# A change to a kernel

A Trainium2 kernel in Tile. Each change is traced through the code before it is run; then its result is given, and at the end why.

## The inputs

The reference program's inputs, by name, type and shape:

~~~text
x: float32 [8, 112, 512]
ctx_2048: float32 [8, 375, 512]
L0_attn_W_K: float32 [16, 128, 512]
L0_attn_W_Q: float32 [16, 128, 512]
L0_attn_W_V: float32 [16, 128, 512]
L0_attn_W_O: float32 [512, 2048]
L0_xattn_Wq: float32 [512, 512]
L0_xattn_Wk: float32 [512, 512]
L0_xattn_Wv: float32 [512, 512]
L0_ffn_gate_w: float32 [8, 512]
L0_ffn_expert_gate: float32 [8, 352, 512]
L0_ffn_expert_up: float32 [8, 352, 512]
L0_ffn_expert_down: float32 [8, 512, 352]
L0_ffn_shared_gate: float32 [704, 512]
L0_ffn_shared_up: float32 [704, 512]
L0_ffn_shared_down: float32 [512, 704]
~~~

## The kernel

This version passes the check below.

~~~python
from contextlib import ExitStack
import concourse.bass as bass
import concourse.tile as tile
from concourse import mybir
from concourse._compat import with_exitstack
F32 = mybir.dt.float32
I32 = mybir.dt.int32
AF = mybir.ActivationFunctionType
ALU = mybir.AluOpType
AX = mybir.AxisListType
P = 128
B, S, D = 8, 112, 512
NT = B * S
TT = NT // P
SP = P - S
ND = D // P
HALF = NT // 2
H, DH = 16, 128
GH = 4
NG = H // GH
M, MC = 375, 125
NM = M // MC
XH, XD = 32, 16
GW = 32
VW = 32
E, TOPK, FF = 8, 2, 352
FCH = ((0, 128), (128, 128), (256, 96))
SH = 704
SL = 128
NS = (NT * TOPK - E) // SL + E
LN_EPS, RMS_EPS = 1e-5, 1e-6
C_ID = 0
C_MASK = C_ID + P
C_TRI = C_MASK + S
C_EO = C_TRI + E * E
C_UP = C_EO + 2
C_STEP = C_UP + P
C_INC = C_STEP + TT
C_TILE = C_INC + E * E
C_SUM = C_TILE + NS
C_END = C_SUM + E
def seq(ap, b):
    if b:
        return ap[..., (b - 1) * P : (b - 1) * P + S]
    axes = " ".join("abcd"[: len(ap.shape) - 1])
    return ap.rearrange(f"{axes} (t i) -> {axes} t i", t=TT)[..., S:]
def like_seq(ap, b):
    if b:
        return ap
    axes = " ".join("abcd"[: len(ap.shape) - 1])
    return ap.rearrange(f"{axes} (t i) -> {axes} t i", t=TT)
@with_exitstack
def decoder_layer(
    ctx: ExitStack, tc: tile.TileContext, x, ctxT, wqk, wv_all, wo, wx, wgate, wsgu, wsd, wegu, wed_a, wed_b, consts, out
):
    nc = tc.nc
    PSUM = bass.MemoryType.PSUM
    cpool = ctx.enter_context(tc.tile_pool(name="const", bufs=1))
    dpool = ctx.enter_context(tc.tile_pool(name="dram", bufs=1, space=bass.MemoryType.DRAM))
    xpool = ctx.enter_context(tc.tile_pool(name="resid", bufs=1))
    xn3pool = ctx.enter_context(tc.tile_pool(name="normed3", bufs=1))
    lnpool = ctx.enter_context(tc.tile_pool(name="ln", bufs=2))
    wpool = ctx.enter_context(tc.tile_pool(name="weights", bufs=3))
    mm = ctx.enter_context(tc.tile_pool(name="mm", bufs=4, space=PSUM))
    sc = ctx.enter_context(tc.tile_pool(name="sc", bufs=4, space=PSUM))
    attention = ctx.enter_context(ExitStack())
    xnpool = attention.enter_context(tc.tile_pool(name="normed", bufs=1))
    ctxpool = attention.enter_context(tc.tile_pool(name="ctx", bufs=2))
    cst = cpool.tile([P, C_END], F32, name="cst")
    ident = cst[:, C_ID : C_ID + P]
    mask = cst[:S, C_MASK : C_MASK + S]
    tri = cst[:, C_TRI : C_TRI + E * E]
    eps_ln = cpool.tile([P, 1], F32, name="eps_ln")
    nc.vector.memset(eps_ln, LN_EPS)
    eps_rms = cpool.tile([P, 1], F32, name="eps_rms")
    nc.vector.memset(eps_rms, RMS_EPS)
    xs = []
    for t in range(TT):
        r = xpool.tile([P, D], F32, name=f"x{t}")
        (nc.scalar if t % 2 else nc.sync).dma_start(out=r, in_=x[t * P : (t + 1) * P, :])
        xs.append(r)
    nc.gpsimd.dma_start(out=cst, in_=consts)
    gw = cpool.tile([P, ND, GW], F32, name="gw")
    ones = cpool.tile([P, P], F32, name="ones")
    nc.vector.memset(ones, 1.0)
    zeros = cpool.tile([P, D], F32, name="zeros")
    nc.gpsimd.memset(zeros, 0.0)
    slots = dpool.tile([NS * SL, D], F32, name="slots")
    routed = dpool.tile([NS * SL, D], F32, name="routed")
    def psum(pool, name):
        return pool.tile([P, 512], F32, tag=pool.name, name=name)
    def load_w(pool, src, name):
        t = pool.tile([P, 4, 512], F32, tag="w", name=name)
        nc.sync.dma_start(out=t, in_=src)
        return t
    def load_ctx(b):
        t = ctxpool.tile([P, ND, M], F32, name=f"ctx{b}", tag="ctx")
        with tc.issue_after(first_weights):
            nc.sync.dma_start(out=t, in_=ctxT[b])
        return t
    def ln_begin(name):
        return lnpool.tile([P, TT, 2], F32, tag="mv", name=f"mv_{name}")
    def ln_stats(mv, t):
        st = lnpool.tile([P, 6], F32, tag="st", name="st")
        nc.vector.bn_stats(st, xs[t])
        nc.vector.bn_aggr(mv[:, t, :], st)
    def ln_rstd(mv, lo, hi):
        rs = lnpool.tile([P, TT], F32, tag="rs", name="rs")
        nc.scalar.activation(rs[:, lo:hi], mv[:, lo:hi, 1], AF.Sqrt, bias=eps_ln)
        nc.vector.reciprocal(rs[:, lo:hi], rs[:, lo:hi])
        return rs
    def ln_normed(mv, rs, t):
        xn = lnpool.tile([P, D], F32, tag="xn", name="xn")
        nc.vector.tensor_scalar(xn, xs[t], mv[:, t, 0:1], rs[:, t : t + 1], ALU.subtract, ALU.mult)
        return xn
    def ln_apply(mv, rs, t, xnT):
        xn = ln_normed(mv, rs, t)
        pt = psum(mm, "ln_t")
        for c in range(ND):
            nc.tensor.transpose(pt[:, c * P : (c + 1) * P], xn[:, c * P : (c + 1) * P], ident)
        nc.scalar.copy(xnT[:, :, t * P : (t + 1) * P], pt.rearrange("p (c s) -> p c s", c=ND))
    xn1 = xnpool.tile([P, ND, NT], F32, tag="xnT", name="xn1")
    mv1 = ln_begin("1")
    def norm1(lo, hi):
        for t in range(lo, hi):
            ln_stats(mv1, t)
        return [ln_rstd(mv1, lo, hi)] * (hi - lo)
    rs1 = norm1(0, 2) + norm1(2, 4)
    for t in range(4):
        ln_apply(mv1, rs1[t], t, xn1)
    mv2 = ln_begin("2")
    with ExitStack() as sa:
        wvpool = sa.enter_context(tc.tile_pool(name="weights_vo", bufs=3))
        qkp = sa.enter_context(tc.tile_pool(name="qk", bufs=1))
        vp = sa.enter_context(tc.tile_pool(name="v", bufs=TT))
        v0p = sa.enter_context(tc.tile_pool(name="v0", bufs=2))
        sp = sa.enter_context(tc.tile_pool(name="soft", bufs=3))
        zp = sa.enter_context(tc.tile_pool(name="z", bufs=1))
        def softmax(b, qT, kT, q0):
            ps = psum(sc, "s")
            for h in range(GH):
                nc.tensor.matmul(
                    like_seq(ps[:S, h * S : (h + 1) * S], b),
                    qT[:, h, (b - 1) * P : (b - 1) * P + S] if b else q0[:, h, :],
                    seq(kT[:, h, :], b),
                    start=True,
                    stop=True,
                )
            s = sp.tile([S, GH, S], F32, tag="s", name="s", bufs=5)
            nc.vector.tensor_tensor(
                s,
                ps[:S, : GH * S].rearrange("q (h p) -> q h p", h=GH),
                mask[:, None, :].to_broadcast([S, GH, S]),
                ALU.add,
            )
            mx = sp.tile([S, GH], F32, tag="mx", name="mx")
            nc.vector.tensor_reduce(mx, s, AX.X, ALU.max)
            nc.vector.tensor_tensor(s, s, mx[:, :, None].to_broadcast([S, GH, S]), ALU.subtract)
            nc.scalar.activation(s, s, AF.Exp, scale=float(DH) ** -0.5)
            sm = sp.tile([S, GH], F32, tag="sm", name="sm")
            nc.vector.tensor_reduce(sm, s, AX.X, ALU.add)
            nc.vector.reciprocal(sm, sm)
            nc.gpsimd.tensor_tensor(s, s, sm[:, :, None].to_broadcast([S, GH, S]), ALU.mult)
            return s
        def turn(s):
            pt = psum(sc, "pT")
            for h in range(GH):
                nc.tensor.transpose(pt[:S, h * S : (h + 1) * S], s[:, h, :], ident[:S, :S])
            sT = sp.tile([S, GH, S], F32, tag="sT", name="sT")
            nc.scalar.copy(sT, pt[:S, : GH * S].rearrange("p (h q) -> p h q", h=GH))
            return sT
        def weighted(b, sT, v, zT):
            pz = psum(sc, "z")
            for h in range(GH):
                nc.tensor.matmul(
                    pz[:, h * S : (h + 1) * S],
                    v[:S, h * DH : (h + 1) * DH],
                    sT[:, h, :],
                    start=True,
                    stop=True,
                )
            nc.vector.tensor_copy(
                seq(zT, b), like_seq(pz[:, : GH * S].rearrange("p (h q) -> p h q", h=GH), b)
            )
        for g in range(NG):
            if g == 0:
                wq, wk = (wpool.tile([P, 4, 512], F32, tag="w", name=f"w{i}_0") for i in range(2))
                for h in range(GH):
                    for i, w in enumerate((wq, wk)):
                        nc.sync.dma_start(out=w[:, h, :], in_=wqk[i, g][:, h, :])
            else:
                wq, wk = (load_w(wpool, wqk[i, g], f"w{i}_{g}") for i in range(2))
            wv = load_w(wvpool, wv_all[g], f"w2_{g}")
            wog = wvpool.tile([P, 4, 512], F32, tag="w", name=f"wo_{g}")
            load = nc.sync.dma_start(out=wog, in_=wo[g])
            if g == 0:
                first_weights = load.ins
                with tc.issue_after(first_weights):
                    nc.sync.dma_start(out=gw, in_=wgate)
                    nc.sync.dma_start(
                        out=slots.rearrange("(j p) d -> p j d", p=P),
                        in_=zeros[:, None, :].to_broadcast([P, NS, D]),
                    )
            qT = qkp.tile([P, GH, NT], F32, tag="qT", name="qT")
            kT = qkp.tile([P, GH, NT], F32, tag="kT", name="kT")
            zT = zp.tile([P, GH, NT], F32, tag="zT", name="zT")
            for half in range(2):
                cols = bass.ds(half * HALF, HALF)
                for h in range(GH):
                    if g == 0 and half == 0 and h == 1:
                        rs1 = norm1(4, TT)
                        for t in range(4, TT):
                            ln_apply(mv1, rs1[t - 4], t, xn1)
                    for w, dst, copy in ((wq, qT, nc.scalar.copy), (wk, kT, nc.vector.tensor_copy)):
                        ps = psum(mm, "qk")
                        for c in range(ND):
                            nc.tensor.matmul(
                                ps[:, :HALF],
                                w[:, h, c * P : (c + 1) * P],
                                xn1[:, c, cols],
                                start=(c == 0),
                                stop=(c == ND - 1),
                            )
                        copy(dst[:, h, cols], ps[:, :HALF])
            soft, turned, vals = {}, {}, {}
            vals[0] = v0p.tile([S, GH * DH], F32, tag="v0", name="v0")
            def value(t):
                ps = psum(mm, "v")
                for c in range(ND):
                    nc.tensor.matmul(
                        ps, xn1[:, c, t * P : (t + 1) * P], wv[:, c, :], start=(c == 0), stop=(c == ND - 1)
                    )
                vals[t + 1] = vp.tile([P, GH * DH], F32, tag="v", name="v")
                nc.scalar.copy(vals[t + 1], ps)
                nc.sync.dma_start(out=vals[0][t * SP : (t + 1) * SP, :], in_=vals[t + 1][S:, :])
            def project_o(t):
                ps = psum(mm, "o")
                for h in range(GH):
                    nc.tensor.matmul(
                        ps,
                        zT[:, h, t * P : (t + 1) * P],
                        wog[:, h, :],
                        start=(h == 0),
                        stop=(h == GH - 1),
                    )
                nc.vector.tensor_tensor(xs[t], ps, xs[t], ALU.add)
                if g == NG - 1:
                    ln_stats(mv2, t)
            q0 = vp.tile([P, GH, S], F32, tag="q0", name="q0", bufs=1)
            nc.gpsimd.tensor_copy(like_seq(q0, 0), seq(qT, 0))
            for i, b in enumerate((1, 0, 2, 3, 4)):
                soft[b] = softmax(b, qT, kT, q0)
                value(i)
            for i in (5, 6):
                value(i)
            for b in (1, 0):
                turned[b] = turn(soft.pop(b))
            for b in range(1, B):
                if b + 4 < B:
                    soft[b + 4] = softmax(b + 4, qT, kT, q0)
                if b + 1 < B:
                    turned[b + 1] = turn(soft.pop(b + 1))
                weighted(b, turned.pop(b), vals.pop(b), zT)
                if b == 2:
                    weighted(0, turned.pop(0), vals.pop(0), zT)
                elif b > 2:
                    project_o(b - 3)
            project_o(TT - 2)
            project_o(TT - 1)
    mv3 = ln_begin("3")
    xn2 = xnpool.tile([P, ND, NT], F32, tag="xnT", name="xn2")
    xn3 = xn3pool.tile([P, ND, NT], F32, name="xn3")
    with ExitStack() as xa:
        kvp = xa.enter_context(tc.tile_pool(name="kv", bufs=2))
        v1p = xa.enter_context(tc.tile_pool(name="v1", bufs=1))
        krp = xa.enter_context(tc.tile_pool(name="kraw", bufs=1))
        qp = xa.enter_context(tc.tile_pool(name="xq", bufs=2))
        qtp = xa.enter_context(tc.tile_pool(name="xqT", bufs=2))
        ep = xa.enter_context(tc.tile_pool(name="exp", bufs=5))
        otp = xa.enter_context(tc.tile_pool(name="oT", bufs=2))
        o0p = xa.enter_context(tc.tile_pool(name="oT0", bufs=1))
        op = xa.enter_context(tc.tile_pool(name="xo", bufs=2))
        wxk, wxv, wxq = (load_w(wpool, wx[i], f"wx{i}") for i in range(3))
        ctxs = {0: load_ctx(0)}
        rawk, rawq, keys, queries, turned = {}, {}, {}, {}, {}
        values = [v1p.tile([MC, NM, XH, VW], F32, name=f"v1_{i}") for i in range(2)]
        for v in values:
            nc.gpsimd.memset(v[:, :, :, XD:], 0.0)
            nc.gpsimd.memset(v[:, :, :, XD : XD + 1], 1.0)
        def head_squares(ps, n, dst, sums):
            nc.scalar.copy(dst, ps[:n, :])
            sq = krp.tile([P, 512], F32, tag="sq", name="sq", bufs=2)
            nc.gpsimd.tensor_tensor(sq[:n], dst, dst, ALU.mult)
            nc.vector.tensor_reduce(sums, sq[:n].rearrange("p (h d) -> p h d", h=XH), AX.X, ALU.add)
        def rms_scale(t):
            nc.scalar.activation(t, t, AF.Sqrt, bias=eps_rms[: t.shape[0]], scale=1.0 / XD)
            nc.vector.reciprocal(t, t)
        def project_k(b, m):
            if m == 0:
                rawk[b] = (
                    krp.tile([MC, NM, 512], F32, tag="kraw", name="kraw"),
                    krp.tile([MC, NM, XH], F32, tag="kss", name="kss"),
                )
            k, ss = rawk[b]
            ps = psum(mm, "k")
            for c in range(ND):
                nc.tensor.matmul(
                    ps[:MC, :],
                    ctxs[b][:, c, m * MC : (m + 1) * MC],
                    wxk[:, c, :],
                    start=(c == 0),
                    stop=(c == ND - 1),
                )
            head_squares(ps, MC, k[:, m, :], ss[:, m, :])
        def project_v(b, m):
            ps = psum(mm, "xv")
            for c in range(ND):
                nc.tensor.matmul(
                    ps[:MC, :],
                    ctxs[b][:, c, m * MC : (m + 1) * MC],
                    wxv[:, c, :],
                    start=(c == 0),
                    stop=(c == ND - 1),
                )
            nc.vector.tensor_copy(
                values[b % 2][:, m, :, :XD], ps[:MC, :].rearrange("p (h d) -> p h d", h=XH)
            )
        def project_q(t):
            q = qp.tile([P, 512], F32, tag="q", name="q")
            ss = qp.tile([P, XH], F32, tag="qss", name="qss")
            ps = psum(mm, "q")
            for c in range(ND):
                nc.tensor.matmul(
                    ps,
                    xn2[:, c, t * P : (t + 1) * P],
                    wxq[:, c, :],
                    start=(c == 0),
                    stop=(c == ND - 1),
                )
            head_squares(ps, P, q, ss)
            rawq[t] = (q, ss)
        def normed_q(t):
            q, qss = rawq.pop(t)
            rms_scale(qss)
            q3 = q.rearrange("p (h d) -> p h d", h=XH)
            nc.vector.tensor_tensor(q3, q3, qss[:, :, None].to_broadcast([P, XH, XD]), ALU.mult)
            pt = psum(mm, "qT")
            for c in range(ND):
                nc.tensor.transpose(pt[:, c * P : (c + 1) * P], q[:, c * P : (c + 1) * P], ident)
            nc.scalar.copy(xn2[:, :, t * P : (t + 1) * P], pt.rearrange("p (c s) -> p c s", c=ND))
        def spread_q(b):
            queries[b] = qtp.tile([P, ND, 2, S], F32, tag="qT2", name="qT2")
            for e in range(2):
                nc.vector.tensor_scalar(
                    like_seq(queries[b][:, :, e, :], b),
                    seq(xn2, b),
                    cst[:, C_EO + e : C_EO + e + 1],
                    None,
                    ALU.mult,
                )
        def normed_k(b):
            k, kss = rawk.pop(b)
            rms_scale(kss.rearrange("p m h -> p (m h)"))
            keys[b] = kvp.tile([P, ND, M], F32, tag="kT2", name="kT2")
            for m in range(NM):
                k3 = k[:, m, :].rearrange("p (h d) -> p h d", h=XH)
                nc.vector.tensor_tensor(
                    k3, k3, kss[:, m, :, None].to_broadcast([MC, XH, XD]), ALU.mult
                )
                pt = psum(mm, "kT")
                for c in range(ND):
                    nc.tensor.transpose(
                        pt[:, c * MC : (c + 1) * MC], k[:, m, c * P : (c + 1) * P], ident[:MC, :MC]
                    )
                nc.scalar.copy(
                    keys[b][:, :, m * MC : (m + 1) * MC],
                    pt[:, : ND * MC].rearrange("p (c s) -> p c s", c=ND),
                )
        def exp_scores(b, cp, m):
            e = ep.tile([MC, 2, 4, 2, S], F32, tag="e", name="e")
            strips = [psum(sc, f"xs{j}") for j in range(4)]
            for ci in range(2):
                for j in range(4):
                    rows = slice(32 * j, 32 * j + 32)
                    nc.tensor.matmul(
                        strips[j][:MC, ci * 2 * S : (ci + 1) * 2 * S],
                        keys[b][rows, 2 * cp + ci, m * MC : (m + 1) * MC],
                        queries[b][rows, 2 * cp + ci, :, :],
                        start=True,
                        stop=True,
                    )
            for j in range(4):
                nc.scalar.activation(
                    e[:, :, j, :, :].rearrange("p c e s -> p c (e s)"),
                    strips[j][:MC, : 4 * S].rearrange("p (c f) -> p c f", c=2),
                    AF.Exp,
                    scale=float(XD) ** -0.5,
                )
            return e
        def weigh(b, cp, es):
            ps = psum(mm, "pv")
            v = values[b % 2]
            for g in range(4):
                for m in range(NM):
                    for j in range(4):
                        h = 4 * g + j
                        nc.tensor.matmul(
                            ps[VW * j : VW * (j + 1), g * S : (g + 1) * S],
                            v[:, m, 16 * cp + h, :],
                            es[m][:, h // 8, (h % 8) // 2, h % 2, :],
                            start=(m == 0),
                            stop=(m == NM - 1),
                        )
            if cp == 0:
                if b == 0:
                    turned[0] = o0p.tile([P, 2, 4, S], F32, name="oT0")
                else:
                    turned[b] = otp.tile([P, 2, 4, P], F32, tag="oT", name="oT")
                    nc.gpsimd.tensor_copy(
                        turned[b][:, :, :, S:], turned[0][:, :, :, (b - 1) * SP : b * SP]
                    )
            nc.vector.tensor_copy(
                turned[b][:, cp, :, :S], ps[:, : 4 * S].rearrange("p (g s) -> p g s", g=4)
            )
        def attend(t):
            oT = turned.pop(t + 1)
            for cp in range(2):
                ps = psum(mm, "o_t")
                for g in range(4):
                    nc.tensor.transpose(ps[:, g * P : (g + 1) * P], oT[:, cp, g, :], ident)
                o = ps.rearrange("p (h d) -> p h d", h=16)
                r = op.tile([P, 16, 1], F32, tag="r", name="r")
                nc.vector.reciprocal(r, o[:, :, XD : XD + 1])
                w = op.tile([P, 16, XD], F32, tag="t", name="t")
                nc.vector.tensor_tensor(w, o[:, :, :XD], r.to_broadcast([P, 16, XD]), ALU.mult)
                half = xs[t][:, cp * 256 : (cp + 1) * 256]
                nc.gpsimd.tensor_tensor(half, half, w.rearrange("p h d -> p (h d)"), ALU.add)
            ln_stats(mv3, t)
        for m in range(NM):
            project_k(0, m)
        for lo, hi in ((0, 4), (4, TT)):
            rs2 = ln_rstd(mv2, lo, hi)
            for t in range(lo, hi):
                ln_apply(mv2, rs2, t, xn2)
                if t >= 1:
                    project_q(t - 1)
                if t >= 2:
                    normed_q(t - 2)
        project_q(TT - 1)
        normed_q(TT - 2)
        project_v(0, 0)
        normed_k(0)
        project_v(0, 1)
        normed_q(TT - 1)
        spread_q(0)
        project_v(0, 2)
        pending = None
        for b in range(B):
            for cp in range(2):
                es = []
                for m in range(NM):
                    es.append(exp_scores(b, cp, m))
                    if m == 0 and pending is not None:
                        weigh(*pending)
                    if m == 1 and cp == 0 and b >= 2:
                        attend(b - 2)
                    if b + 1 < B:
                        if cp == 0:
                            if m == 0:
                                ctxs[b + 1] = load_ctx(b + 1)
                            project_k(b + 1, m)
                        else:
                            project_v(b + 1, m)
                pending = (b, cp, es)
            if b + 1 < B:
                spread_q(b + 1)
                if b == 5:
                    rs3 = ln_rstd(mv3, 0, 4)
                normed_k(b + 1)
                if b == 5:
                    for t in range(4):
                        ln_apply(mv3, rs3, t, xn3)
        weigh(*pending)
        attend(TT - 1)
    attention.close()
    with ExitStack() as ff:
        ep = ff.enter_context(tc.tile_pool(name="experts", bufs=1))
        shp = ff.enter_context(tc.tile_pool(name="shared", bufs=1))
        gp = ff.enter_context(tc.tile_pool(name="silu", bufs=2))
        rp = ff.enter_context(tc.tile_pool(name="route", bufs=1))
        tp = ff.enter_context(tc.tile_pool(name="slot", bufs=2))
        hidden = shp.tile([P, 6, NT], F32, name="hidden")
        wex = ep.tile([P, E, ND, 2 * FF], F32, name="wex")
        def load_shared(i):
            w = load_w(wpool, wsgu[i], f"sw{i}")
            return w.rearrange("p c (i k f) -> p c i k f", i=2, k=2)
        def shared_chunk(i, half, w):
            cols = bass.ds(half * HALF, HALF)
            both = []
            for k, pool in ((0, mm), (1, sc))[: 2 if i < 5 else 1]:
                ps = psum(pool, "gu")
                for c in range(ND):
                    nc.tensor.matmul(
                        ps[:, :HALF], w[:, c, i % 2, k, :], xn3[:, c, cols], start=(c == 0), stop=(c == ND - 1)
                    )
                both.append(ps[:, :HALF])
            n = P
            if i == 5:
                n = P // 2
                both = [both[0][:n], both[0][n:]]
            g = gp.tile([P, HALF], F32, tag="g", name="g")
            nc.scalar.activation(g[:n], both[0], AF.Silu)
            nc.vector.tensor_tensor(hidden[:n, i, cols], g[:n], both[1], ALU.mult)
        def route():
            part = rp.tile([P, NT], F32, name="part")
            for half, copy in ((0, nc.scalar.copy), (1, nc.vector.tensor_copy)):
                cols = bass.ds(half * HALF, HALF)
                pl = psum(mm, "lgT")
                for c in range(ND):
                    nc.tensor.matmul(
                        pl[GW * c : GW * (c + 1), :HALF], gw[:, c, :], xn3[:, c, cols], start=True, stop=True
                    )
                copy(part[:, cols], pl[:, :HALF])
            ps = psum(mm, "lg")
            for t in range(TT):
                nc.tensor.matmul(
                    ps[:, t * E : (t + 1) * E],
                    part[:, t * P : (t + 1) * P],
                    cst[:, C_SUM : C_SUM + E],
                    start=True,
                    stop=True,
                )
            red = rp.tile([P, TT], F32, name="red")
            p = rp.tile([P, TT, E], F32, name="prob")
            lg = ps[:, : TT * E].rearrange("p (b e) -> p b e", b=TT)
            full = [P, TT, E, E]
            def per_token(t):
                return t[:, :, None].to_broadcast([P, TT, E])
            nc.vector.tensor_reduce(red, lg, AX.X, ALU.max)
            nc.vector.tensor_tensor(p, lg, per_token(red), ALU.subtract)
            nc.scalar.activation(p, p, AF.Exp)
            tot = rp.tile([P, TT], F32, name="tot")
            nc.vector.tensor_reduce(tot, p, AX.X, ALU.add)
            nc.vector.reciprocal(tot, tot)
            nc.vector.tensor_tensor(p, p, per_token(tot), ALU.mult)
            other = p[:, :, None, :].to_broadcast(full)
            own = p[:, :, :, None].to_broadcast(full)
            above = rp.tile(full, F32, name="above")
            equal = rp.tile(full, F32, name="equal")
            nc.vector.tensor_tensor(above, other, own, ALU.is_gt)
            nc.vector.tensor_tensor(equal, other, own, ALU.is_equal)
            flat = equal.rearrange("p b i j -> p b (i j)")
            nc.vector.tensor_tensor(flat, flat, tri[:, None, :].to_broadcast([P, TT, E * E]), ALU.mult)
            nc.vector.tensor_tensor(above, above, equal, ALU.add)
            rank = rp.tile([P, TT, E], F32, name="rank")
            nc.vector.tensor_reduce(rank, above, AX.X, ALU.add)
            chosen = rp.tile([P, TT, E], F32, name="chosen")
            nc.vector.tensor_scalar(chosen, rank, float(TOPK), None, ALU.is_lt)
            before = psum(mm, "before")
            count = psum(mm, "count")
            c2 = chosen.rearrange("p b e -> p (b e)")
            nc.tensor.matmul(before[:, : TT * E], cst[:, C_UP : C_UP + P], c2, start=True, stop=True)
            nc.tensor.matmul(count[:, : TT * E], ones, c2, start=True, stop=True)
            run = rp.tile([P, TT + 1, E], F32, name="run")
            nc.vector.memset(run[:, 0, :], 0.0)
            for t in range(TT):
                nc.vector.tensor_tensor(run[:, t + 1, :], run[:, t, :], count[:, t * E : (t + 1) * E], ALU.add)
            steps = rp.tile([P, E, TT], F32, name="steps")
            nc.vector.tensor_tensor(
                steps,
                run[:, TT, :, None].to_broadcast([P, E, TT]),
                cst[:, None, C_STEP : C_STEP + TT].to_broadcast([P, E, TT]),
                ALU.is_gt,
            )
            tiles = rp.tile([P, E], F32, name="tiles")
            nc.vector.tensor_reduce(tiles, steps, AX.X, ALU.add)
            sums = rp.tile([P, E, E], F32, name="sums")
            nc.vector.tensor_tensor(
                sums,
                tiles[:, None, :].to_broadcast([P, E, E]),
                cst[:, C_INC : C_INC + E * E].rearrange("p (i j) -> p i j", i=E),
                ALU.mult,
            )
            ends = rp.tile([P, E], F32, name="ends")
            nc.vector.tensor_reduce(ends, sums, AX.X, ALU.add)
            first = rp.tile([P, E], F32, name="first")
            nc.vector.tensor_tensor(first, ends, tiles, ALU.subtract)
            slot = rp.tile([P, TT, E], F32, name="slot")
            nc.vector.tensor_tensor(
                slot, before[:, : TT * E].rearrange("p (b e) -> p b e", b=TT), run[:, :TT, :], ALU.add
            )
            nc.vector.scalar_tensor_tensor(
                slot, first[:, None, :].to_broadcast([P, TT, E]), float(SL), slot, ALU.mult, ALU.add
            )
            at = rp.tile([P, TOPK, TT], I32, name="at")
            share = rp.tile([P, TOPK, TT], F32, name="share")
            for k in range(TOPK):
                mine = rp.tile([P, TT, E], F32, name=f"mine{k}")
                nc.vector.scalar_tensor_tensor(mine, rank, float(k), slot, ALU.is_equal, ALU.mult)
                nc.vector.tensor_reduce(red, mine, AX.X, ALU.add)
                nc.vector.tensor_copy(at[:, k, :], red)
            for t in range(TT):
                scatter(t, at)
            past = rp.tile([1, NS, E], F32, name="past")
            nc.vector.tensor_tensor(
                past,
                ends[:1, None, :].to_broadcast([1, NS, E]),
                cst[:1, C_TILE : C_TILE + NS, None].to_broadcast([1, NS, E]),
                ALU.is_le,
            )
            of = rp.tile([1, NS], F32, name="of")
            nc.vector.tensor_reduce(of, past, AX.X, ALU.add)
            expert = rp.tile([1, NS], I32, name="expert")
            nc.vector.tensor_scalar(expert, of, float(E - 1), None, ALU.min)
            for k in range(TOPK):
                mine = rp.tile([P, TT, E], F32, name=f"prob{k}")
                nc.vector.scalar_tensor_tensor(mine, rank, float(k), p, ALU.is_equal, ALU.mult)
                nc.vector.tensor_reduce(share[:, k, :], mine, AX.X, ALU.add)
            nc.vector.tensor_tensor(tot, share[:, 0, :], share[:, 1, :], ALU.add)
            nc.vector.tensor_scalar(tot, tot, 1e-20, None, ALU.add)
            nc.vector.reciprocal(tot, tot)
            nc.vector.tensor_tensor(share, share, tot[:, None, :].to_broadcast([P, TOPK, TT]), ALU.mult)
            return at, share, expert
        scattered = []
        rows = []
        def normed_row(t):
            pool, tag = ((tp, "xt"), (tp, "y"), (lnpool, "xn"))[t // 2 % 3]
            r = pool.tile([P, D], F32, tag=tag, name=f"row{t}")
            nc.gpsimd.tensor_scalar(
                r, xs[t], mv3[:, t, 0:1], rs3s[t][:, t : t + 1], ALU.subtract, ALU.mult
            )
            rows.append(r)
        def scatter(t, at):
            if t >= 6:
                normed_row(t)
            for k in range(TOPK):
                i = nc.gpsimd.indirect_dma_start(
                    out=slots,
                    out_offset=bass.IndirectOffsetOnAxis(ap=at[:, k, t : t + 1], axis=0),
                    in_=rows[t],
                    in_offset=None,
                )
                for other in scattered:
                    tc.declare_no_dep(i.ins, other.ins, reason="no two rows have the same slot")
                scattered.append(i)
        def fetch(j, expert):
            xt = tp.tile([SL, D], F32, tag="xt", name="xt")
            nc.sync.dma_start(out=xt, in_=slots[j * SL : (j + 1) * SL, :])
            e = nc.sync.value_load(expert[:1, j : j + 1], min_val=0, max_val=E - 1)
            wd = wpool.tile([P, 4, 512], F32, tag="w", name="wd")
            nc.sync.dma_start(out=wd[:, 0:2, :], in_=wed_a[bass.ds(e, 1)].rearrange("o p c d -> (o p) c d"))
            nc.sync.dma_start(
                out=wd[: FCH[2][1], 2, :], in_=wed_b[bass.ds(e, 1)].rearrange("o p d -> (o p) d")
            )
            pt = psum(mm, "xt_t")
            for c in range(ND):
                nc.tensor.transpose(pt[:, c * SL : (c + 1) * SL], xt[:, c * P : (c + 1) * P], ident)
            xT = tp.tile([P, ND, SL], F32, tag="xT", name="xT")
            nc.scalar.copy(xT, pt.rearrange("p (c s) -> p c s", c=ND))
            return xT, wd
        def gate_up(j, xT, expert):
            e = nc.tensor.value_load(expert[:1, j : j + 1], min_val=0, max_val=E - 1)
            gu = [psum(sc, "gate"), psum(sc, "up")]
            for c in range(ND):
                for k in range(2):
                    nc.tensor.matmul(
                        gu[k][:, :FF],
                        xT[:, c, :],
                        wex[:, bass.ds(e, 1), c, k * FF : (k + 1) * FF].rearrange("p o f -> p (o f)"),
                        start=(c == 0),
                        stop=(c == ND - 1),
                    )
            g = tp.tile([SL, FF], F32, tag="sg", name="sg")
            nc.scalar.activation(g, gu[0][:, :FF], AF.Silu)
            h = tp.tile([SL, FF], F32, tag="sh", name="sh")
            nc.vector.tensor_tensor(h, g, gu[1][:, :FF], ALU.mult)
            return h
        def down(j, h, wd):
            pt = psum(mm, "h_t")
            hT = tp.tile([P, 3, SL], F32, tag="hT", name="hT")
            for i, (f0, fn) in enumerate(FCH):
                nc.tensor.transpose(pt[:fn, i * SL : (i + 1) * SL], h[:, f0 : f0 + fn], ident)
            nc.vector.tensor_copy(hT[:, :2, :], pt[:, : 2 * SL].rearrange("p (c s) -> p c s", c=2))
            nc.vector.tensor_copy(hT[: FCH[2][1], 2, :], pt[: FCH[2][1], 2 * SL : 3 * SL])
            ps = psum(mm, "y")
            for i, (_, fn) in enumerate(FCH):
                nc.tensor.matmul(
                    ps, hT[:fn, i, :], wd[:fn, i, :], start=(i == 0), stop=(i == len(FCH) - 1)
                )
            y = tp.tile([SL, D], F32, tag="y", name="y")
            nc.scalar.copy(y, ps)
            nc.sync.dma_start(out=routed[j * SL : (j + 1) * SL, :], in_=y)
        def finish(t, at, share):
            got = []
            for k in range(TOPK):
                r = tp.tile([P, D], F32, tag=("xt", "y")[k], name=f"got{k}")
                nc.gpsimd.indirect_dma_start(
                    out=r,
                    out_offset=None,
                    in_=routed,
                    in_offset=bass.IndirectOffsetOnAxis(ap=at[:, k, t : t + 1], axis=0),
                )
                got.append(r)
            ps = psum(mm, "ys")
            for i in range(6):
                n = P if i < 5 else P // 2
                nc.tensor.matmul(
                    ps, hidden[:n, i, t * P : (t + 1) * P], wsd_t[i // 3][:n, i % 3, :], start=(i == 0), stop=(i == 5)
                )
            nc.vector.tensor_tensor(xs[t], ps, xs[t], ALU.add)
            for k in range(TOPK):
                nc.vector.scalar_tensor_tensor(
                    xs[t], got[k], share[:, k, t : t + 1], xs[t], ALU.mult, ALU.add
                )
            nc.sync.dma_start(out=out[t * P : (t + 1) * P, :], in_=xs[t])
        sw = [load_shared(i) for i in range(3)]
        for e in range(E):
            nc.sync.dma_start(out=wex[:, e], in_=wegu[e])
        rs3b = ln_rstd(mv3, 4, TT)
        rs3s = [rs3] * 4 + [rs3b] * (TT - 4)
        shared_chunk(0, 0, sw[0])
        for t in range(4, TT):
            ln_apply(mv3, rs3b, t, xn3)
        for t in range(6):
            normed_row(t)
        shared_chunk(1, 0, sw[0])
        at, share, expert = route()
        for i, half in ((0, 1), (1, 1), *((i, half) for i in range(2, 6) for half in range(2))):
            shared_chunk(i, half, sw[i // 2])
        ready = {0: fetch(0, expert)}
        h = {}
        for j in range(NS + 1):
            if j + 1 < NS:
                ready[j + 1] = fetch(j + 1, expert)
            if j < NS:
                h[j] = gate_up(j, ready[j][0], expert)
            if j >= 1:
                down(j - 1, h.pop(j - 1), ready.pop(j - 1)[1])
        wsd_t = []
        for i in range(2):
            w = wpool.tile([P, 4, 512], F32, tag="w", name=f"wsd{i}")
            nc.sync.dma_start(out=w[:, :3, :], in_=wsd[:, 3 * i : 3 * i + 3, :])
            wsd_t.append(w)
        for t in range(TT):
            finish(t, at, share)
def _constants():
    import numpy as np
    c = np.zeros((P, C_END), np.float32)
    c[:, C_ID : C_ID + P] = np.eye(P)
    c[:S, C_MASK : C_MASK + S] = np.where(np.tril(np.ones((S, S))) > 0, 0.0, -1e10)
    c[:, C_TRI : C_TRI + E * E] = np.tril(np.ones((E, E)), -1).reshape(-1)
    c[:, C_EO] = (np.arange(P) // XD) % 2 == 0
    c[:, C_EO + 1] = (np.arange(P) // XD) % 2 == 1
    c[:, C_UP : C_UP + P] = np.triu(np.ones((P, P)), 1)
    c[:, C_STEP : C_STEP + TT] = SL * np.arange(TT)
    c[:, C_INC : C_INC + E * E] = np.tril(np.ones((E, E))).reshape(-1)
    c[:, C_TILE : C_TILE + NS] = np.arange(NS)
    c[:, C_SUM : C_SUM + E] = np.arange(P)[:, None] % GW == np.arange(E)
    return c
def kernel(**inputs):
    import numpy as np
    import concourse.bacc as bacc
    from concourse.bass_utils import run_bass_kernel_spmd
    a = {k: np.asarray(v) for k, v in inputs.items()}
    def rows_first(w):
        w = np.swapaxes(w, -1, -2)
        w = w.reshape(*w.shape[:-2], -1, P, w.shape[-1])
        return np.swapaxes(w, -3, -2)
    qkv = np.stack([a[f"L0_attn_W_{n}"].reshape(NG, GH * DH, D) for n in "QKV"])
    wo = a["L0_attn_W_O"].reshape(D, NG, GH * DH).transpose(1, 0, 2)
    kv = np.concatenate([a["L0_xattn_Wk"], a["L0_xattn_Wv"]], axis=0)
    wx = np.stack([kv[0::2], kv[1::2], a["L0_xattn_Wq"]])
    sg, su = (a[f"L0_ffn_shared_{n}"] for n in ("gate", "up"))
    sgu = np.stack([sg[:640].reshape(5, P, D), su[:640].reshape(5, P, D)], axis=1).reshape(10 * P, D)
    sgu = np.concatenate([sgu, sg[640:], su[640:], np.zeros((P, D), np.float32)]).reshape(3, 4 * P, D)
    sd = np.zeros((6 * P, D), np.float32)
    sd[:SH] = a["L0_ffn_shared_down"].T
    egu = np.concatenate([a["L0_ffn_expert_gate"], a["L0_ffn_expert_up"]], axis=1)
    ed = a["L0_ffn_expert_down"].transpose(0, 2, 1)
    arrays = {
        "x": np.concatenate([a["x"][1:], a["x"][0].reshape(TT, SP, D)], axis=1).reshape(NT, D),
        "ctxT": rows_first(a["ctx_2048"]),
        "wqk": rows_first(qkv[:2]).reshape(2, NG, P, ND, GH, DH).swapaxes(3, 4).reshape(2, NG, P, GH, D),
        "wv": rows_first(qkv[2]),
        "wo": rows_first(wo),
        "wx": rows_first(wx),
        "wgate": rows_first(np.pad(a["L0_ffn_gate_w"], ((0, GW - E), (0, 0)))),
        "wsgu": rows_first(sgu),
        "wsd": sd.reshape(6, P, D).transpose(1, 0, 2),
        "wegu": rows_first(egu),
        "wed_a": ed[:, :256].reshape(E, 2, P, D).transpose(0, 2, 1, 3),
        "wed_b": ed[:, 256:],
        "consts": _constants(),
    }
    arrays = {f"in_{k}": np.ascontiguousarray(v) for k, v in arrays.items()}
    nc = bacc.Bacc("TRN2", target_bir_lowering=False, num_devices=1)
    args = [
        nc.dram_tensor(k, v.shape, mybir.dt.from_np(v.dtype), kind="ExternalInput").ap()
        for k, v in arrays.items()
    ]
    out = nc.dram_tensor("out_x", (NT, D), F32, kind="ExternalOutput").ap()
    with tile.TileContext(nc) as tc:
        decoder_layer(tc, *args, out)
    r = run_bass_kernel_spmd(nc, [arrays], core_ids=[0])
    y = r.results[0]["out_x"].reshape(TT, P, D)
    return np.concatenate([y[:, S:].reshape(1, S, D), y[:, :S]], axis=0)
~~~

## The check

Each version is built for the chip and then run in the instruction-level simulator with its race detector on. The run must end, and the outputs must be finite and agree with the reference within bounds. A version can fail by a data race, a semaphore race, a deadlock, NaN or inf, wrong values, a read of memory that it has not written, or a refusal by the build. The simulator fills memory that was never written with NaN and refuses most reads of bytes that still belong to an earlier tile. Tile gives a tile its slot at its first write; tiles of one tag take their slots in the order in which the code first writes them, while other ready work may be reordered; a deadlock over slots is found when the kernel is built.

## Change 1, to the kernel above

~~~diff
--- before.py
+++ after.py
@@ -28,6 +28,7 @@
 SH = 704
 SL = 128
 NS = (NT * TOPK - E) // SL + E
+NS_MIN = NT * TOPK // SL
 LN_EPS, RMS_EPS = 1e-5, 1e-6
 C_ID = 0
 C_MASK = C_ID + P
@@ -37,7 +38,7 @@
 C_STEP = C_UP + P
 C_INC = C_STEP + TT
 C_TILE = C_INC + E * E
-C_SUM = C_TILE + NS
+C_SUM = C_TILE + NS + 2
 C_END = C_SUM + E
 def seq(ap, b):
     if b:
@@ -612,6 +613,14 @@
             nc.vector.tensor_reduce(of, past, AX.X, ALU.add)
             expert = rp.tile([1, NS], I32, name="expert")
             nc.vector.tensor_scalar(expert, of, float(E - 1), None, ALU.min)
+            n = NS + 2 - NS_MIN
+            last = ends[:1, E - 1 :].to_broadcast([1, n])
+            work = rp.tile([1, n], I32, name="work")
+            used = rp.tile([1, 2, n], F32, name="used")
+            for k in range(2):
+                c0 = C_TILE + NS_MIN - 2 * k
+                nc.vector.tensor_tensor(used[:, k, :], last, cst[:1, c0 : c0 + n], ALU.is_gt)
+            nc.vector.tensor_tensor(work, used[:, 0, :], used[:, 1, :], ALU.add)
             for k in range(TOPK):
                 mine = rp.tile([P, TT, E], F32, name=f"prob{k}")
                 nc.vector.scalar_tensor_tensor(mine, rank, float(k), p, ALU.is_equal, ALU.mult)
@@ -620,7 +629,7 @@
             nc.vector.tensor_scalar(tot, tot, 1e-20, None, ALU.add)
             nc.vector.reciprocal(tot, tot)
             nc.vector.tensor_tensor(share, share, tot[:, None, :].to_broadcast([P, TOPK, TT]), ALU.mult)
-            return at, share, expert
+            return at, share, expert, work
         scattered = []
         rows = []
         def normed_row(t):
@@ -658,9 +667,8 @@
             xT = tp.tile([P, ND, SL], F32, tag="xT", name="xT")
             nc.scalar.copy(xT, pt.rearrange("p (c s) -> p c s", c=ND))
             return xT, wd
-        def gate_up(j, xT, expert):
+        def gate_up(j, xT, expert, gu):
             e = nc.tensor.value_load(expert[:1, j : j + 1], min_val=0, max_val=E - 1)
-            gu = [psum(sc, "gate"), psum(sc, "up")]
             for c in range(ND):
                 for k in range(2):
                     nc.tensor.matmul(
@@ -670,23 +678,26 @@
                         start=(c == 0),
                         stop=(c == ND - 1),
                     )
+        def gated(gu):
             g = tp.tile([SL, FF], F32, tag="sg", name="sg")
             nc.scalar.activation(g, gu[0][:, :FF], AF.Silu)
             h = tp.tile([SL, FF], F32, tag="sh", name="sh")
             nc.vector.tensor_tensor(h, g, gu[1][:, :FF], ALU.mult)
             return h
-        def down(j, h, wd):
+        def turn_hidden(h):
             pt = psum(mm, "h_t")
             hT = tp.tile([P, 3, SL], F32, tag="hT", name="hT")
             for i, (f0, fn) in enumerate(FCH):
                 nc.tensor.transpose(pt[:fn, i * SL : (i + 1) * SL], h[:, f0 : f0 + fn], ident)
             nc.vector.tensor_copy(hT[:, :2, :], pt[:, : 2 * SL].rearrange("p (c s) -> p c s", c=2))
             nc.vector.tensor_copy(hT[: FCH[2][1], 2, :], pt[: FCH[2][1], 2 * SL : 3 * SL])
-            ps = psum(mm, "y")
+            return hT
+        def down(hT, wd, ps):
             for i, (_, fn) in enumerate(FCH):
                 nc.tensor.matmul(
                     ps, hT[:fn, i, :], wd[:fn, i, :], start=(i == 0), stop=(i == len(FCH) - 1)
                 )
+        def keep(j, ps):
             y = tp.tile([SL, D], F32, tag="y", name="y")
             nc.scalar.copy(y, ps)
             nc.sync.dma_start(out=routed[j * SL : (j + 1) * SL, :], in_=y)
@@ -724,18 +735,38 @@
         for t in range(6):
             normed_row(t)
         shared_chunk(1, 0, sw[0])
-        at, share, expert = route()
+        at, share, expert, work = route()
         for i, half in ((0, 1), (1, 1), *((i, half) for i in range(2, 6) for half in range(2))):
             shared_chunk(i, half, sw[i // 2])
         ready = {0: fetch(0, expert)}
-        h = {}
-        for j in range(NS + 1):
+        h, hT = {}, {}
+        for j in range(NS_MIN):
+            ready[j + 1] = fetch(j + 1, expert)
+            gu = [psum(sc, "gate"), psum(sc, "up")]
+            gate_up(j, ready[j][0], expert, gu)
+            h[j] = gated(gu)
+            if j >= 1:
+                ps = psum(mm, "y")
+                down(turn_hidden(h.pop(j - 1)), ready.pop(j - 1)[1], ps)
+                keep(j - 1, ps)
+        for j in range(NS_MIN, NS + 2):
             if j + 1 < NS:
                 ready[j + 1] = fetch(j + 1, expert)
-            if j < NS:
-                h[j] = gate_up(j, ready[j][0], expert)
-            if j >= 1:
-                down(j - 1, h.pop(j - 1), ready.pop(j - 1)[1])
+            i = j - 2
+            gu = [psum(sc, "gate"), psum(sc, "up")] if j < NS else None
+            ps = psum(mm, "y") if i >= NS_MIN - 1 else None
+            k = nc.tensor.value_load(work[:1, j - NS_MIN : j - NS_MIN + 1], min_val=0, max_val=2)
+            for arm in tc.Switch({mybir.EngineType.PE: k}, 3):
+                if arm == 2 and gu:
+                    gate_up(j, ready[j][0], expert, gu)
+                if arm >= 1 and ps is not None:
+                    down(hT[i], ready[i][1], ps)
+            if gu:
+                h[j] = gated(gu)
+            if j - 1 in h:
+                hT[j - 1] = turn_hidden(h.pop(j - 1))
+            if ps is not None:
+                keep(i, ps)
         wsd_t = []
         for i in range(2):
             w = wpool.tile([P, 4, 512], F32, tag="w", name=f"wsd{i}")
@@ -754,7 +785,7 @@
     c[:, C_UP : C_UP + P] = np.triu(np.ones((P, P)), 1)
     c[:, C_STEP : C_STEP + TT] = SL * np.arange(TT)
     c[:, C_INC : C_INC + E * E] = np.tril(np.ones((E, E))).reshape(-1)
-    c[:, C_TILE : C_TILE + NS] = np.arange(NS)
+    c[:, C_TILE : C_TILE + NS + 2] = np.arange(NS + 2)
     c[:, C_SUM : C_SUM + E] = np.arange(P)[:, None] % GW == np.arange(E)
     return c
 def kernel(**inputs):
~~~

### Trace

1. Hunks in order.
 - `NS_MIN = NT * TOPK // SL`; `C_SUM` moves up by 2 columns.
 - `route()` adds `work` ([1, n] I32) and `used` ([1, 2, n] F32) in the bufs=1 pool `rp`, and returns `work`.
 - `gate_up` takes `gu` from outside; `gated` holds the Silu and multiply.
 - `down` is split into `turn_hidden`, `down`, `keep`.
 - The loop becomes a static part for j < NS_MIN and a part with `tc.Switch` on the PE. It touches tags `w`, `xt`, `xT`, `sg`, `sh`, `hT`, `y` and PSUM tags `mm` and `sc`.
 - `_constants` fills NS + 2 tile numbers.

2. Numbers. NT = 896 and TT = 7, so NT·TOPK = 1792. NS = 1784 // 128 + 8 = 13 + 8 = 21. NS_MIN = 14, and n = 9. The sum of ceil(count/128) over 8 experts is at least 14 and at most 21, so tiles 0..13 are always used, which makes the static loop sound.

3. Constants. `C_TILE` now holds 0..22 in 23 columns and `C_SUM` starts right after them. For k=0, c0 reads columns 14..22; for k=1, 12..20. Both lie inside the 23. `C_END` follows, and `cst` and its DMA take the new width from both sides. Closed.

4. Operands of `work`. `ends[:1, E - 1 :]` is [1, 1] broadcast to [1, 9], SBUF on partition 0 like `cst[:1, ...]`, so both inputs start in one quadrant. `ends` is written by the earlier reduce. `used` is fully written for k = 0 and 1 before the add. An int32 output of an fp32 result of 0, 1 or 2 is exact; `expert` is produced the same way by `tensor_scalar`. The value is (last > j) + (last > j−2): 2 means tile j is used, 1 means only tile j−2 is, 0 neither. Index j − 14 runs 0..8. Legal.

5. Static loop, j=0: fetch(1), gate_up(0), h[0]. j=1: fetch(2), gate_up(1), down(0), keep(0). j=13: fetch(14), gate_up(13), down(12), keep(12). It leaves h = {13} and ready = {13, 14}.

6. Second loop, j=14: fetch(15); i=12, so `ps` is None; `gate_up(14)` only in arm 2; h[14]; hT[13] from h[13]. j=15: fetch(16), i=13, `ps` exists, arms 1 and 2 run down(13); keep(13); hT[14]. j=20: no fetch, down(18). j=21: `gu` is None, down(19), hT[20]. j=22: down(20), keep(20). Every tile 13..20 has its hT and its keep; no missing key.

7. Slots of `hT` (bufs=2): at trip j hT[j−2] is read, then hT[j−1] is written, in the slot of hT[j−3], already used. Fits. `sc` takes two tiles per trip out of four; `mm` takes xt_t, y, h_t out of four, each drained within the trip. Fits.

8. Slots of tag `w` (bufs=3). At j=15 the code writes wd(16) while wd(13), wd(14), wd(15) are held and down(13) comes later in the same trip. Is that four in three, hence a deadlock? wd(16) waits for down(13). down(13) needs hT[13] and wd(13), both earlier. gate_up(15), in the same Switch, needs xT(15), loaded in the previous trip. Nothing in that Switch reads wd(16). The fetch's transposes read xt(16), whose DMA precedes the wd DMA on the sync queue and whose slot is free. So no cycle follows from data; the wait only removes prefetch. It would become a cycle only if code before the Switch could not be scheduled after it; an If block is one discrete unit, and other ready work may move around it. This stays a smaller risk, not a finding.

9. Skipped arms. Which instructions depend on what an arm writes? For j < 21, `h[j] = gated(gu)` stands after the Switch with no condition: `nc.scalar.activation(g, gu[0][:, :FF], AF.Silu)` and the multiply by `gu[1]`. Likewise `keep(i, ps)` copies all 512 columns of `ps`. The only writers of these `gu` tiles are the matmuls of `gate_up`, in `if arm == 2 and gu`; the only writer of `ps` is `down`, in arms 1 and 2. `psum(...)` itself writes nothing, and a tile takes its slot at its first write.

10. Does a skip happen? 1792 choices over 8 experts average 224, so about two tiles each with some experts at one or three: roughly 16 to 19 in all. Reaching 21 needs nearly all counts just over a multiple of 128. Take last = 17. At j=17, work = (17>17) + (17>15) = 1: `gate_up(17)` does not run, yet the Silu reads `gu[0]`. The `sc` bank under it holds the gate or up sums of tile 15 or 16. At j=19, work = 0 and `keep(17)` reads a bank of `mm` that last held an earlier tile such as `h_t` or `xt_t`.

11. Are values harmed? The old sums are finite, so Silu and product are most likely finite. Rows of skipped tiles go to `routed` rows that no `at` index names, since `first` and `slot` only reach rows under `ends`. So the output would be right if stale reads were allowed. The simulator, however, refuses most reads of bytes that still belong to an earlier tile, and with the arm skipped nothing executed gives those bytes to the new tile. No `memset` or `start=True` matmul outside the arms closes this.

12. Remaining: ordering. The Trainium skill's page on PSUM says that TensorE and ScalarE must be kept apart per bank and quadrant. The Tile dependencies cover the arm's matmuls against the following ScalarE and VectorE reads; how increments are balanced for an arm not taken lies in the unseen Switch. All consumers of `y`, `h` and `routed` run on every path, so their own counts are unconditional. Empty arms (arms 0 and 1 at j=14, for instance) hold no instructions of the kernel to order.

13. Weighing. The index arithmetic, shapes and slot counts hold, apart from the tight `w` tag, which costs a wait. The fault met first would be the unconditional read of `gu` (then `ps`) on the first trip whose arm is skipped, around j = 15 to 19 for ordinary routing. The expected result is a refused read of a PSUM tile that was not written on the taken path. The main doubt is whether the ownership tracking follows the executed writes or the traced ones; with the latter, the version would pass.

Verdict before the run: it reads memory that it has not written, or goes out of bounds (chance of passing: 38 in 100).

### Result

The version read memory that it had not written, or went out of bounds.

~~~text
RuntimeError: Attempt to read data for psum tensor gate_6142 (id: 662) accessed memory that's potentially conflicting with
  - gate_6000 (line 92, id: 652)
~~~

## Trying a fix

Step 9 found it: gate_6142 (id 662) is a `gu[0]` whose writer was skipped, and the message's "line 92, id: 652" belongs to gate_6000, the bank's earlier owner. Each skipping arm must write the PSUM tiles read after the Switch; `ps` in arm 0 has the same slip.

~~~diff
--- before.py
+++ after.py
@@ -760,6 +760,11 @@
                 if arm == 2 and gu:
                     gate_up(j, ready[j][0], expert, gu)
+                elif gu:
+                    for blank in gu:
+                        nc.tensor.matmul(blank[:, :FF], zeros[:, :P], zeros[:, :FF], start=True, stop=True)
                 if arm >= 1 and ps is not None:
                     down(hT[i], ready[i][1], ps)
+                elif ps is not None:
+                    nc.tensor.matmul(ps, zeros[:, :P], zeros, start=True, stop=True)
             if gu:
                 h[j] = gated(gu)
~~~

Every arm now writes all 352 columns of both `gu` tiles and all 512 of `ps` on all 128 partitions, so each later read meets its own finite tile. No tile is added, and `zeros` lives in the constant pool. The remaining risk is how the Switch balances semaphores when the arms hold different numbers of matmuls, and whether the waits of a skipped `down` on `wd` still protect its slot. Chance of passing: 77 in 100.

The patched version passed the check.

The run confirms that the two reads are defined on the arms it took; the patched version was not run on a chip. It cures the fault and gives up part of the change: a skipped arm still runs one to three fill matmuls on the PE. "Each skipping arm must write" is too strong: one unconditional write of `gu` and `ps` before the Switch would also do, though no run tested that place.

## Why change 1 failed

The rule that decides is the checker's, stated with the check: most reads of bytes that still belong to an earlier tile are refused, this Silu's among them. The run adds that only an executed write hands them over. Before the change `gate_up` and `down` ran for each of the NS tiles, so each reader had its own tile's sums.

By the same code a chip would likely give right outputs from the failing version too (not run), since no `at` names a skipped tile's rows of `routed`; the semaphores of a skipped arm are not printed.

The trace in hindsight. Steps 9 to 11 decided it. Recounted, NS = 21, NS_MIN = 14, n = 9 and the columns 14..22 and 12..20 hold.

The result settles step 13's doubt: ownership follows executed writes, because a traced matmul in an untaken arm did not claim the bytes. The first trip, "around j = 15 to 19", and the `mm` tile under `ps`, "such as `h_t` or `xt_t`", were guesses; the message names only a gate pair.

The wait on tag `w` in step 8 stands in the patched version with the same fetches and the same `down` in the Switch, so it is no deadlock there. The `ps` read of step 10 never showed in a message of its own; the patched version fills `ps` in arm 0.

To carry over. When a producer is moved into a runtime Switch arm while its reader stays outside, check that every path, including the skipped one, leaves the read tile written under that same tile. A fresh pool tile per trip does not inherit what its slot held.
